# A change to a kernel

A Trainium2 kernel in raw Bass. Each change is traced through the code before it is run; then its result is given, and at the end why.

## The inputs

From the reference program:

~~~python
kernel_name = 'mk_gnn_ffn_d1_gnn_r8_b538a9'
_drawn_inputs = setup_inputs
def setup_inputs(seed: int=0):
    np.random.seed(seed)
    _w = jnp.asarray
    def _rec_inputs():
        import jax
        import jax.numpy as jnp
        _gk = jax.random.key(seed)
        x = -6.415e-05 + 1 * jax.random.normal(jax.random.fold_in(_gk, 1), (2500, 512), jnp.float32)
        src = jax.random.randint(jax.random.fold_in(_gk, 2), (80000,), 0, 2500, jnp.int32)
        dst = jax.random.randint(jax.random.fold_in(_gk, 3), (80000,), 0, 2500, jnp.int32)
        _o = jnp.argsort(dst, stable=True)
        src = src[_o]
        dst = dst[_o]
        return (x, src, dst)
    x, src, dst = _rec_inputs()
    def _L0_gnn_setup():
        import jax, jax.numpy as jnp
        import numpy as np
        N_NODES = 2500
        key = jax.random.key(seed)
        ks = jax.random.split(key, 6)
        d = 512
        E = 80000
        x = jax.random.normal(ks[0], (N_NODES, d), dtype=jnp.float32)
        edge_index = jax.random.randint(ks[1], (2, E), 0, N_NODES, dtype=jnp.int64)
        s = 1.0 / np.sqrt(d)
        W1 = jax.random.uniform(ks[2], (d, d), jnp.float32, -s, s)
        b1 = jax.random.uniform(ks[3], (d,), jnp.float32, -s, s)
        W2 = jax.random.uniform(ks[4], (d, d), jnp.float32, -s, s)
        b2 = jax.random.uniform(ks[5], (d,), jnp.float32, -s, s)
        return {'x': x, 'edge_index': edge_index, 'W1': W1, 'b1': b1, 'W2': W2, 'b2': b2}
    _L0_gnn_all = _L0_gnn_setup()
    _L0_gnn_in = {k: v for k, v in _L0_gnn_all.items() if k in ('W1', 'b1', 'W2', 'b2')}
    del _L0_gnn_all
    def _L0_ffn_setup():
        import jax, jax.numpy as jnp
        import numpy as np
        B, L, D, H, E, K = (8, 1024, 512, 256, 8, 2)
        SCALE = 0.02
        key = jax.random.key(seed)
        ks = jax.random.split(key, 6)
        return {'x': jax.random.normal(ks[0], (B, L, D), dtype=jnp.float32), 'Wg': jax.random.normal(ks[1], (D, E), dtype=jnp.float32) * SCALE, 'W1': jax.random.normal(ks[2], (E, D, H), dtype=jnp.float32) * SCALE, 'b1': jax.random.normal(ks[3], (E, H), dtype=jnp.float32) * SCALE, 'W2': jax.random.normal(ks[4], (E, H, D), dtype=jnp.float32) * SCALE, 'b2': jax.random.normal(ks[5], (E, D), dtype=jnp.float32) * SCALE}
    _L0_ffn_all = _L0_ffn_setup()
    _L0_ffn_in = {k: v for k, v in _L0_ffn_all.items() if k in ('Wg', 'W1', 'b1', 'W2', 'b2')}
    del _L0_ffn_all
    return {'x': x, 'src': src, 'dst': dst, 'L0_gnn_W1': _L0_gnn_in['W1'], 'L0_gnn_b1': _L0_gnn_in['b1'], 'L0_gnn_W2': _L0_gnn_in['W2'], 'L0_gnn_b2': _L0_gnn_in['b2'], 'L0_ffn_Wg': _L0_ffn_in['Wg'], 'L0_ffn_W1': _L0_ffn_in['W1'], 'L0_ffn_b1': _L0_ffn_in['b1'], 'L0_ffn_W2': _L0_ffn_in['W2'], 'L0_ffn_b2': _L0_ffn_in['b2']}
def setup_inputs(seed=0):
    import zlib
    import numpy as np
    out = dict(_drawn_inputs(seed))
    spreads = {}
    factors = {'L0_gnn_b1': 8.0, 'L0_gnn_b2': 3.601, 'L0_ffn_b1': 36.336, 'L0_ffn_b2': 6.562}
    for name, (base, spread) in spreads.items():
        noise = np.random.default_rng([zlib.crc32(name.encode()), seed]).standard_normal(out[name].shape)
        drawn = base * np.exp(spread * noise) if base else spread * noise
        out[name] = jnp.asarray(drawn.astype(out[name].dtype))
    for name, factor in factors.items():
        out[name] = (out[name] * factor).astype(out[name].dtype)
    return out
~~~

## The kernel

This version passes the check below. Parts that the changes do not touch are left out, as marked.

~~~python
from contextlib import ExitStack
import concourse.bass as bass
from concourse import mybir
F32 = mybir.dt.float32
F32R = mybir.dt.float32r
F16 = mybir.dt.float16
BF16 = mybir.dt.bfloat16
I32 = mybir.dt.int32
U32 = mybir.dt.uint32
ALU = mybir.AluOpType
ACT = mybir.ActivationFunctionType
AX = mybir.AxisListType
N, D, E = 2500, 512, 80000
P = 125
T = N // P
KC = D // 128
CH = 128
NCH = E // CH
CPP = NCH // P
W = 20
NW = N // W
MW = W * T
HW = W // 2
MH = MW // 2
KS = 4
SL = 2 * KS
FULL = 255
ROWS = 640
G = 5
GN = N // G
WG = NW // G
PARTS = 5
WP = WG // PARTS
TP = T // PARTS
LOOK = 3
RING = 4
NE, H, HC = 8, 256, 2
B = 256
NB = (2 * N + NE * (B - 1)) // B
MOST = -(-N // B)
SPREAD = 8
NT = 2 * (NB + 1)
PAD = 512
SCALE = 32768.0
XB = 3
CUTS = (slice(0, 112), slice(112, P))
FAR = -1.0e4
EPS = 1e-5
ROUND = 12582912.0
def gnn_moe(nc, x, src, dst, gW1, gb1, gW2, gb2, Wg, eW1, eb1, eW2, eb2, out):
    ctx = ExitStack()
    with ctx:
        def sem(name):
            return ctx.enter_context(nc.semaphore(name))
        def allocator(stack):
            return lambda name, shape, dt: stack.enter_context(nc.sbuf_tensor(name, shape, dt))
        edge_rows = nc.dram_tensor("edge_rows", [ROWS, 2 * CH], F32).ap()
        spans_d = nc.dram_tensor("spans_d", [2, NCH], F32).ap()
        xt_d = nc.dram_tensor("xt_d", [N, D], F32).ap()
        range_d = nc.dram_tensor("range_d", [1, 2 * NW + 1], I32).ap()
        counts_d = nc.dram_tensor("counts_d", [2, 128, T, N], BF16).ap()
# ... lines 62 to 74 left out
        sb = allocator(graph)
# ... lines 76 to 91 left out
        turned = ExitStack()
# ... lines 93 to 107 left out
        sb = allocator(early)
# ... lines 109 to 135 left out
        sb = allocator(late)
# ... lines 137 to 146 left out
        graph.close()
        ffn = ExitStack()
        sb = allocator(ffn)
        w_raw = sb("w_raw", [128, 2, 2, KC * H], F32)
        w1_hi, w1_lo, w2_hi, w2_lo = [], [], [], []
        for e in range(NE):
            if e == NE - 1:
# ... lines 154 to 157 left out
            for name, tensors, shape in (("w1_hi", w1_hi, [128, KC, H]), ("w1_lo", w1_lo, [128, KC, H]),
                                         ("w2_hi", w2_hi, [128, HC, D]), ("w2_lo", w2_lo, [128, HC, D])):
# ... lines 160 to 183 left out
        sb = allocator(route)
        before = sb("before", [P, P], F16)
# ... lines 186 to 208 left out
        sb = allocator(work)
# ... lines 210 to 221 left out
        psum = ctx.enter_context(nc.psum_tensor("psum", [128, 8, 512], F32))
        WIN, AGG, SM = 0, 2, 6
        names = (
# ... lines 225 to 230 left out
            "gate_taken top_ready topi_ready dve_step act_step pool_step "
            "spare_out x2_landed route_tables chosen_ready ranked slots_known at_tile_ready parts_ready spread_ready spread_done tokens_ready "
            "shifted_ready exp_ready score_parts score_spread targets_ready "
            "ew_in_a ew_in_b w_hi_ready w_lo_ready eb_in b2_in_a b2_in_b xg_in_a xg_in_b xg_in_c x_now_ready turned xT_hi_ready xT_ready up_done "
            "gelu_ready he_ready down_done y0_taken y1_taken y_scaled waits_known rows_free y_out_a y_out_b").split()
        S = {n: sem(n) for n in names}
        block = ctx.enter_context(nc.Block())
        x_tiles = x.rearrange("(p t) d -> p t d", t=T)
        x_in_sems = [S["x_in_a"], S["x_in_b"], S["x_in_c"], S["x_in_d"]]
        res_in = [S["res_in_" + c] for c in "abcd"]
        x2_out = [S["x2_out_" + c] for c in "abcd"]
        ew_in = [S["ew_in_a"], S["ew_in_b"]]
        xg_in = [S["xg_in_" + c] for c in "abc"]
        y_out = [S["y_out_a"], S["y_out_b"]]
        b2_in = [S["b2_in_a"], S["b2_in_b"]]
        def stepper(eng, s):
            count = [0]
            def step(ins):
                ins.then_inc(s, 1)
                count[0] += 1
                eng.wait_ge(s, count[0])
            return step
        def mlp1_chunks(part):
            return {0: (0, 1), 1: (2, 3)}.get(part, ())
        def mlp2_tiles(part):
            return {3: (0, 1), 4: (2, 3)}.get(part, ())
        @block.sync
        def _(sp):
# ... lines 259 to 269 left out
            for t in range(T):
                if t == 4:
# ... lines 272 to 279 left out
                    sp.wait_ge(S["spans_out"], 16)
                    sp.dma_start(spans_b[:], spans_d.rearrange("(o a) c -> o a c", o=1).broadcast_to([NW, 2, NCH])).then_inc(S["spans_in"], 16)
                if t >= 4:
                    sp.wait_ge(S["xn_ready"], t - 3)
# ... lines 284 to 304 left out
            def store(g, tiles):
                for q in tiles:
                    n = 4 * g + q
                    rows = slice(n * P, (n + 1) * P)
                    sp.wait_ge(S["xt_ready"], n + 1)
                    for cut in CUTS:
                        sp.dma_start(out[rows, :][cut], x2[cut, q]).then_inc(x2_out[q], 16)
                        sp.dma_start(xt_d[rows, :][cut], xt[cut, q]).then_inc(x2_out[q], 16)
            def group_counts(n, g):
                return counts[:, g % 2], counts_d[n, :, :, g * GN:(g + 1) * GN]
            def load_expert(e):
                if e >= 2:
                    sp.wait_ge(S["w_hi_ready"], e - 1)
                    sp.wait_ge(S["w_lo_ready"], e - 1)
                sp.dma_start(w_raw[:, e % 2, 0].rearrange("p (k h) -> p k h", k=KC),
                             eW1[e].rearrange("(k p) h -> p k h", p=128)).then_inc(ew_in[e % 2], 16)
                sp.dma_start(w_raw[:, e % 2, 1].rearrange("p (k h) -> p k h", k=HC),
                             eW2[e].rearrange("(k p) h -> p k h", p=128)).then_inc(ew_in[e % 2], 16)
            sp.dma_start(out[N:N + PAD, :], x[0:PAD, :]).then_inc(S["spare_out"], 16)
            for it in range(G + 1):
                if 0 <= it - 3:
                    store(it - 3, (2, 3))
# ... lines 327 to 336 left out
                        sp.wait_ge(S["counts_in"], 16 * (it + 1))
                    sp.sem_inc(S["counts_final"], 1)
            sp.wait_ge(S["agg_done"], G)
            load_expert(0)
            load_expert(1)
            store(G - 2, (2, 3))
            store(G - 1, range(4))
            load_expert(2)
            for q in range(4):
                sp.wait_ge(x2_out[q], 64 * G)
            sp.wait_ge(S["spare_out"], 16)
            sp.sem_inc(S["x2_landed"], 1)
            sp.wait_ge(S["gate_done"], T)
            sp.dma_start(eb1_col[:], eb1.rearrange("e (k p) -> p (e k)", p=128), allow_slow_non_contiguous=True).then_inc(S["eb_in"], 16)
            load_expert(3)
            load_expert(4)
            def load_bias(k):
                expert = sp.value_load(expert_i[0:1, k:k + 1], min_val=0, max_val=NE - 1)
                if k >= 2:
                    sp.wait_ge(S["y0_taken"], k)
                    sp.wait_ge(S["y1_taken"], k)
                sp.dma_start(b2_now[:, k % 2], eb2[bass.ds(expert, 1), :].broadcast_to([128, D])).then_inc(b2_in[k % 2], 16)
            def let_add(k):
                if k == 3:
                    sp.wait_ge(S["waits_known"], 1)
                if k >= 2:
                    sp.wait_ge(y_out[k % 2], 32 * (k // 2))
                if k in (1, 2):
                    sp.wait_ge(y_out[(k - 1) % 2], 32)
                elif k >= 3:
                    landed = sp.value_load(landed_i[0:1, k:k + 1], min_val=32, max_val=32 * NB)
                    sp.wait_ge(y_out[(k - 1) % 2], landed)
                sp.sem_inc(S["rows_free"], 1)
            sp.wait_ge(S["slots_known"], 1)
            sp.wait_ge(S["spread_done"], 1)
            load_bias(0)
            load_bias(1)
            load_expert(5)
            for k in range(NB):
                if k >= 1 and k + 1 < NB:
                    load_bias(k + 1)
                let_add(k)
                if k in (1, 3):
                    load_expert(6 + k // 2)
            for b in range(2):
                sp.wait_ge(y_out[b], 32 * ((NB + 1 - b) // 2))
        @block.gpsimd
        def _(pool):
# ... lines 385 to 413 left out
            def low_parts(a, b):
                for t in range(a, b):
                    pool.wait_ge(S["xn_hi_ready"], t + 1)
                    pool.tensor_tensor(xn_lo[:, t], xn[:, t % 2], xn_hi[:, t], ALU.subtract).then_inc(S["xn_lo_ready"], 1)
            low_parts(0, LOOK)
            pool.wait_ge(S["idx_ready"], 1)
# ... lines 420 to 425 left out
            for n, (hi, lo, s) in enumerate(((W1_hi, W1_lo, S["w1_in"]), (W2_hi, W2_lo, S["w2_in"]))):
                pool.wait_ge(s, 16)
                step(pool.tensor_copy(hi[:], W_raw[:]))
                pool.tensor_tensor(lo[:], W_raw[:], hi[:].bitcast(F32), ALU.subtract).then_inc(S["w_split"], 1)
            def split_low(e):
                pool.wait_ge(ew_in[e % 2], 32 * (e // 2 + 1))
                pool.wait_ge(S["w_hi_ready"], e + 1)
                pool.tensor_tensor(w1_lo[e][:], w_raw[:, e % 2, 0].rearrange("p (k h) -> p k h", k=KC), w1_hi[e][:].bitcast(F32), ALU.subtract)
                pool.tensor_tensor(w2_lo[e][:], w_raw[:, e % 2, 1].rearrange("p (k h) -> p k h", k=HC), w2_hi[e][:].bitcast(F32), ALU.subtract)\
                    .then_inc(S["w_lo_ready"], 1)
            pool.wait_ge(S["small_in"], 48)
            for g in range(G):
                for m in range(KC):
# ... lines 439 to 441 left out
                    pool.tensor_tensor(h1_lo[:, m], h1[:, m % 2], h1_hi[:, m].bitcast(F32), ALU.subtract)\
                        .then_inc(S["h1_split"], 1)
                for q in range(4):
                    pool.wait_ge(res_in[q], 32 * (g + 1))
                    pool.tensor_tensor(x_res[:, q], x_res[:, q], b2_row[:], ALU.add).then_inc(S["res_sum"], 1)
            for e in range(2):
                split_low(e)
            pool.wait_ge(S["mlp1_done"], 4 * G)
            pool.iota(iota_128[:], pattern=[[1, 128]], base=0, channel_multiplier=0, **small)
            pool.iota(iota_nt[:], pattern=[[1, NT]], base=0, channel_multiplier=0, **small)
            pool.iota(iota_n[:], pattern=[[0, 2], [1, T], [0, 2]], base=0, channel_multiplier=0, **small)
            pool.iota(iota_p[:], pattern=[[0, 1]], base=1, channel_multiplier=1, **small)
# ... lines 454 to 464 left out
            def gather(k):
                if k >= XB:
                    pool.wait_ge(S["x_now_ready"], k - XB + 1)
                for i in range(2):
                    pool.indirect_dma_start(out=xg[:, k % XB, i], out_offset=None, in_=xt_d[:, :],
                                            in_offset=bass.IndirectOffsetOnAxis(ap=token_i[:, 2 * k + i:2 * k + i + 1], axis=0)).then_inc(xg_in[k % XB], 16)
            def add_rows(k):
                pool.wait_ge(S["rows_free"], k + 1)
                for i in range(2):
                    pool.wait_ge(S["y_scaled"], 2 * k + i + 1)
                    pool.indirect_dma_start(out=out[:, :], in_=y[:, k % 2, i], in_offset=None,
                                            out_offset=bass.IndirectOffsetOnAxis(ap=target_i[:, 2 * k + i:2 * k + i + 1], axis=0),
                                            compute_op=ALU.add).then_inc(y_out[k % 2], 16)
            split_low(2)
            pool.wait_ge(S["x2_landed"], 1)
            pool.wait_ge(S["tokens_ready"], 1)
            for k in range(XB):
# ... lines 482 to 489 left out
        def _(act):
            step = stepper(act, S["act_step"])
            for n, (raw, s) in enumerate(((gW1, S["w1_in"]), (gW2, S["w2_in"]))):
# ... lines 493 to 495 left out
                if n == 0:
                    act.dma_start(Wg_sb[:], Wg.rearrange("(k p) e -> p k e", p=128)).then_inc(S["small_in"], 16)
                    act.dma_start(b1_col[:], gb1.rearrange("(k p) -> p k", p=128), allow_slow_non_contiguous=True).then_inc(S["small_in"], 16)
                    act.dma_start(b2_row[:], gb2.rearrange("(o n) -> o n", o=1).broadcast_to([P, D])).then_inc(S["small_in"], 16)
                    act.wait_ge(S["tables"], 2)
                    for t in range(T):
                        act.wait_ge(S["stats_ready"], t + 1)
                        act.activation(std1[:, t:t + 1], mv1[:, t, 1:2], ACT.Sqrt, bias=eps_t[0:P, 0:1]).then_inc(S["std_ready"], 1)
                        if t >= 1:
                            act.wait_ge(S["xn_ready"], t)
                            act.activation(xn_hi[:, t - 1], xn[:, (t - 1) % 2], ACT.Copy).then_inc(S["xn_hi_ready"], 1)
                    act.wait_ge(S["xn_ready"], T)
                    act.activation(xn_hi[:, T - 1], xn[:, (T - 1) % 2], ACT.Copy).then_inc(S["xn_hi_ready"], 1)
            act.wait_ge(S["small_in"], 48)
            def load_residual(g, q):
                if g >= 1:
                    act.wait_ge(S["x2_ready"], 4 * (g - 1) + q + 1)
                for cut in CUTS:
                    act.dma_start(x_res[cut, q], x[(4 * g + q) * P:(4 * g + q + 1) * P, :][cut]).then_inc(res_in[q], 16)
            def std2s(g, tiles):
                for q in tiles:
                    act.wait_ge(S["x2_ready"], 4 * g + q + 1)
                    act.activation(ln2[:, q % 2, 8:9], ln2[:, q % 2, 7:8], ACT.Sqrt, bias=eps_t[0:P, 0:1])\
                       .then_inc(S["std2_ready"], 1)
            def gate_rows(g, tiles):
                for q in tiles:
                    n = 4 * g + q
                    act.wait_ge(S["xt_turned"], n + 1)
                    if q == 0:
                        act.wait_ge(S["h1_split"], 4 * (g + 2))
                    if q >= 2:
                        act.wait_ge(S["gate_done"], n - 1)
                    act.activation(h1[:, q % 2], psum[:, SM + q % 2, 0:KC * P], ACT.Copy).then_inc(S["xt_T_ready"], 1)
            def last_gate_rows(g, q):
                n = 4 * g + q
                act.wait_ge(S["xt_turned"], n + 1)
                if g == G - 1:
                    act.wait_ge(S["gate_done"], n - 3)
                act.activation(gate_x[:, q], psum[:, WIN + q % 2, 0:KC * P], ACT.Copy).then_inc(S["xt_T_ready"], 1)
            def split_high(e):
                act.wait_ge(ew_in[e % 2], 32 * (e // 2 + 1))
                act.activation(w1_hi[e][:], w_raw[:, e % 2, 0].rearrange("p (k h) -> p k h", k=KC), ACT.Copy)
                act.activation(w2_hi[e][:], w_raw[:, e % 2, 1].rearrange("p (k h) -> p k h", k=HC), ACT.Copy).then_inc(S["w_hi_ready"], 1)
            def sums_high(g):
                act.wait_ge(S["agg_done"], g + 1)
                for c in range(KC):
                    if c == 0 and g >= 1:
                        act.wait_ge(S["mlp1_done"], 4 * g)
                    act.activation(hT_hi[:, c], psum[:, AGG + c, 0:GN], ACT.Copy).then_inc(S["hT_hi_ready"], 1)
            def relu(g, m, bank):
                act.wait_ge(S["mlp1_done"], 4 * g + m + 1)
                if 4 * g + m >= 2:
                    act.wait_ge(S["h1_split"], 4 * g + m - 1)
                if m < 2 and g >= 2:
                    act.wait_ge(S["gate_done"], 4 * (g - 1))
                if m == 0 and g >= 1:
                    act.wait_ge(S["mlp2_done"], 4 * g)
                for half in (h1[:, m % 2], h1_hi[:, m]):
                    ins = act.activation(half, psum[:, bank, 0:GN], ACT.Relu, bias=b1_col[:, m:m + 1])
                ins.then_inc(S["relu_ready"], 1)
            for it in range(G + 1):
                g = it - 2
                for part in range(PARTS):
# ... lines 559 to 566 left out
                    for j in range(WP):
                        if it < G:
# ... lines 569 to 573 left out
                            act.activation(counts[:, it % 2, :, place:place + W],
                                           psum[:, WIN + j % 2, 0:MW].rearrange("p (w h) -> p h w", w=W),
                                           ACT.Copy).then_inc(S["counts_ready"], 1)
                        if 0 <= it - 3 and (part, j) == (2, 2):
                            gate_rows(it - 3, (0, 1))
# ... lines 579 to 591 left out
                relu(G - 1, m, (WIN, WIN + 1, SM, SM + 1)[m])
            for q in range(4):
                last_gate_rows(G - 2, q)
            split_high(0)
            std2s(G - 1, (0,))
            split_high(1)
            std2s(G - 1, (1, 2))
            last_gate_rows(G - 1, 0)
            std2s(G - 1, (3,))
            for q in range(1, 4):
                last_gate_rows(G - 1, q)
            split_high(2)
            act.wait_ge(S["shifted_ready"], 1)
            act.activation(shifted[:], shifted[:], ACT.Exp)
            act.activation(share[:], share[:], ACT.Exp).then_inc(S["exp_ready"], 1)
# ... lines 607 to 611 left out
            act.wait_ge(S["at_tile_ready"], 1)
            act.activation(token_part[:, :, 0], at_tile[:], ACT.Copy, scale=iota_p[:]).then_inc(S["parts_ready"], 1)
            def turned_high(k):
                for i in range(2):
                    act.wait_ge(S["turned"], 2 * k + i + 1)
                    act.activation(xT_hi[:, :, i * 128:(i + 1) * 128], psum[:, i].rearrange("p (c n) -> p c n", c=KC), ACT.Copy)\
                       .then_inc(S["xT_hi_ready"], 1)
            def take_block(k):
                act.wait_ge(xg_in[k % XB], 32 * (k // XB + 1))
                if k >= 1:
                    act.wait_ge(S["turned"], 2 * k)
                act.activation(x_now[:], xg[:, k % XB], ACT.Copy).then_inc(S["x_now_ready"], 1)
            take_block(0)
            turned_high(0)
            take_block(1)
            act.wait_ge(S["eb_in"], 16)
            act.wait_ge(S["slots_known"], 1)
            act.wait_ge(S["targets_ready"], 1)
            for k in range(NB):
                expert = act.value_load(expert_i[0:1, k:k + 1], min_val=0, max_val=NE - 1)
                for m in range(HC):
                    act.wait_ge(S["up_done"], HC * k + m + 1)
                    if k >= 1:
                        act.wait_ge(S["he_ready"], HC * (k - 1) + m + 1)
                    act.activation(he[:, m], psum[:, 2 + m, 0:B], ACT.Gelu, bias=eb1_col[:, bass.ds(expert * HC + m, 1)])\
                       .then_inc(S["gelu_ready"], 1)
                turned_high(k + 1)
                if k + 2 <= NB:
                    take_block(k + 2)
                if k in (1, 3, 5):
                    split_high(5 + k // 2)
                for i, taken in enumerate((S["y0_taken"], S["y1_taken"])):
                    act.wait_ge(taken, k + 2)
                    act.activation(y[:, k % 2, i], y[:, k % 2, i], ACT.Copy, scale=slot_score[:, 2 * k + i:2 * k + i + 1])\
                       .then_inc(S["y_scaled"], 1)
        @block.vector
        def _(dve):
# ... lines 649 to 660 left out
            def normalise(t):
                dve.wait_ge(x_in_sems[t % 4], 32 * (t // 4 + 1))
                step(dve.bn_stats(stat1[:, t], x_in[:, t % 4]))
                dve.bn_aggr(mv1[:, t], stat1[:, t]).then_inc(S["stats_ready"], 1)
            def normalise_end(t):
                dve.wait_ge(S["std_ready"], t + 1)
                step(dve.reciprocal(rstd1[:, t:t + 1], std1[:, t:t + 1]))
                if t >= 2:
                    dve.wait_ge(S["xn_lo_ready"], t - 1)
                ins = dve.tensor_scalar(xn[:, t % 2], x_in[:, t % 4], mv1[:, t, 0:1], rstd1[:, t:t + 1],
                                        ALU.subtract, ALU.mult)
                ins.then_inc(S["xn_ready"], 1)
# ... lines 673 to 691 left out
            def take_rows(k):
                at = 256 * (k % 2)
                keys = psum[:, AGG + k // 2, at:at + NW].rearrange("p (w o) -> p w o", o=1)
                lows = psum[:, AGG + k // 2, at + 128:at + 128 + NW].rearrange("p (w o) -> p w o", o=1)
                base = win_base[:, k // KS].rearrange("p (w o) -> p w o", o=1)
                dve.tensor_tensor(key_w[:, :, k], keys.broadcast_to([128, NW, 2]), base.broadcast_to([128, NW, 2]), ALU.subtract)
                dve.tensor_copy(lo_w[:, :, k], lows.broadcast_to([128, NW, 2])).then_inc(S["rows_used"], 1)
            for t in range(T):
                normalise(t)
# ... lines 701 to 714 left out
            with dve.If(flag > 0):
# ... lines 716 to 736 left out
                with dve.Fori(0, NW) as w:
# ... lines 738 to 751 left out
                    dve.wait_ge(S["gen_half"], w + 1)
                    dve.tensor_tensor(gen_counts[:, 1], window_sum, gen_counts[:, 0], ALU.subtract).then_inc(S["gen_split"], 1)
                dve.wait_ge(S["gen_stored"], NW + 1)
            def one_hots(w):
                if w >= RING:
                    dve.wait_ge(S["win_done"], w - RING + 1)
                for hot, iota, value, width in ((hot_key, iota_key, key_w, MH), (hot_lo, iota_lo, lo_w, 128)):
                    shape = [128, SL, width // 2, 2]
                    ins = dve.tensor_tensor(hot[:, w % RING].rearrange("p s (n two) -> p s n two", two=2),
                                            iota[:].rearrange("p (o n two) -> p o n two", o=1, two=2).broadcast_to(shape),
                                            value[:, w].rearrange("p s (o two) -> p s o two", o=1).broadcast_to(shape),
                                            ALU.is_equal)
                ins.then_inc(S["hot_ready"], 1)
            def split_sums(g):
                if g == 0:
                    dve.wait_ge(S["w_split"], 2)
                for c in range(KC):
                    dve.wait_ge(S["hT_hi_ready"], 4 * g + c + 1)
                    dve.tensor_tensor(hT_lo[:, c], psum[:, AGG + c, 0:GN], hT_hi[:, c].bitcast(F32), ALU.subtract)\
                       .then_inc(S["hT_ready"], 1)
            def residual(g, q):
                n = 4 * g + q
                bank = AGG + q if g == G - 1 else SM + q % 2
                dve.wait_ge(S["mlp2_done"], n + 1)
                dve.wait_ge(S["res_sum"], n + 1)
                if g >= 1:
                    dve.wait_ge(x2_out[q], 64 * g)
                step(dve.tensor_tensor(x2[:, q], psum[0:P, bank, :], x_res[:, q], ALU.add))
                step(dve.bn_stats(ln2[:, q % 2, 0:6], x2[:, q]))
                dve.bn_aggr(ln2[:, q % 2, 6:8], ln2[:, q % 2, 0:6]).then_inc(S["x2_ready"], 1)
            def residual_end(g, q):
                n = 4 * g + q
                dve.wait_ge(S["std2_ready"], n + 1)
                if g >= 1:
                    dve.wait_ge(S["xt_turned"], n - 3)
                step(dve.reciprocal(ln2[:, q % 2, 9:10], ln2[:, q % 2, 8:9]))
                dve.tensor_scalar(xt[:, q], x2[:, q], ln2[:, q % 2, 6:7], ln2[:, q % 2, 9:10],
                                  ALU.subtract, ALU.mult).then_inc(S["xt_ready"], 1)
            def gate_take(g, tiles):
                base = WIN if g >= G - 2 else SM
                for q in tiles:
                    n = 4 * g + q
                    dve.wait_ge(S["gate_done"], n + 1)
                    dve.tensor_copy(logits[:, n], psum[0:P, base + q % 2, 0:NE]).then_inc(S["gate_taken"], 1)
                for q in tiles:
                    n = 4 * g + q
                    dve.wait_ge(S["gate_taken"], n + 1)
                    dve.max(top[:, n], logits[:, n]).then_inc(S["top_ready"], 1)
                for q in tiles:
                    n = 4 * g + q
                    dve.wait_ge(S["top_ready"], n + 1)
                    dve.max_index(topi[:, n], top[:, n], logits[:, n]).then_inc(S["topi_ready"], 1)
# ... lines 804 to 836 left out
                residual_end(G - 1, q)
            for q in range(4):
                gate_take(G - 1, (q,))
            def over(ap, shape):
                return ap.broadcast_to(shape)
            dve.wait_ge(S["topi_ready"], T)
            step(dve.tensor_copy(topf[:], topi[:, :, 0:2].rearrange("p n c -> p c n")))
            experts = iota_e[:].rearrange("p (o e) -> p o e", o=1).broadcast_to([P, T, NE])
# ... lines 845 to 872 left out
            step(dve.tensor_scalar(dest_tile[:], dest_tile[:], ROUND, ROUND, ALU.add, ALU.subtract))
            def twice(ap):
                return ap.rearrange("p (n o) -> p n o", o=1).broadcast_to([P, 2 * T, 2])
            def pairs(ap):
                return ap.rearrange("p n (s two) -> p n s two", two=2)
            def row_pairs(ap, rows):
                return ap.rearrange("p (o s two) -> p o s two", o=1, two=2).broadcast_to([P, rows, ap.shape[-1] // 2, 2])
            def pair_over(ap, rows, width):
                return ap.rearrange("p n (o two) -> p n o two", o=1).broadcast_to([P, rows, width // 2, 2])
            dve.tensor_copy(dest_tile16[:], twice(dest_tile[:]))
# ... lines 883 to 896 left out
            step(dve.tensor_scalar(expert_f[:], expert_f[:], float(NE - 1), None, ALU.min))
            dve.tensor_copy(expert_i[:], expert_f[:])
            dve.tensor_copy(end_i[:], block_end[0:1]).then_inc(S["slots_known"], 1)
            dve.wait_ge(S["spread_done"], 1)
            step(dve.tensor_copy(token_low[:], psum[:, 2, 0:NT]))
            step(dve.scalar_tensor_tensor(token_f[:], psum[:, 2, NT:2 * NT], float(P), token_low[:], ALU.mult, ALU.add))
            dve.tensor_scalar(token_i[:], token_f[:], 1.0, 0.0, ALU.subtract, ALU.max).then_inc(S["tokens_ready"], 1)
            dve.wait_ge(S["exp_ready"], 1)
            step(dve.tensor_reduce(total[:], shifted[:], AX.X, ALU.add))
# ... lines 906 to 923 left out
            def turned_low(k):
                for i in range(2):
                    dve.wait_ge(S["xT_hi_ready"], 2 * k + i + 1)
                    part = slice(i * 128, (i + 1) * 128)
                    dve.tensor_tensor(xT_lo[:, :, part], psum[:, i].rearrange("p (c n) -> p c n", c=KC),
                                      xT_hi[:, :, part].bitcast(F32), ALU.subtract).then_inc(S["xT_ready"], 1)
            def split_low_here(e):
                dve.wait_ge(ew_in[e % 2], 32 * (e // 2 + 1))
                dve.wait_ge(S["w_hi_ready"], e + 1)
                dve.wait_ge(S["w_lo_ready"], e)
                dve.tensor_tensor(w1_lo[e][:], w_raw[:, e % 2, 0].rearrange("p (k h) -> p k h", k=KC), w1_hi[e][:].bitcast(F32), ALU.subtract)
                dve.tensor_tensor(w2_lo[e][:], w_raw[:, e % 2, 1].rearrange("p (k h) -> p k h", k=HC), w2_hi[e][:].bitcast(F32), ALU.subtract)\
                   .then_inc(S["w_lo_ready"], 1)
            split_low_here(3)
            split_low_here(4)
            turned_low(0)
            dve.wait_ge(S["score_spread"], 1)
            step(dve.tensor_scalar(score_low[:], psum[:, 6, NT:2 * NT], 1.0 / SCALE, None, ALU.mult))
# ... lines 942 to 945 left out
            for k in range(NB):
                for m in range(HC):
                    dve.wait_ge(S["gelu_ready"], HC * k + m + 1)
                    if k >= 1:
                        dve.wait_ge(S["down_done"], 2 * k)
                    step(dve.tensor_copy(he_hi[:, m], he[:, m]))
                    dve.tensor_tensor(he_lo[:, m], he[:, m], he_hi[:, m].bitcast(F32), ALU.subtract).then_inc(S["he_ready"], 1)
                turned_low(k + 1)
                if k in (1, 3, 5):
                    split_low_here(5 + k // 2)
                dve.wait_ge(b2_in[k % 2], 16 * (k // 2 + 1))
                if k >= 2:
                    dve.wait_ge(y_out[k % 2], 32 * (k // 2))
# ... lines 959 to 962 left out
        def _(pe):
# ... lines 964 to 997 left out
            def window(w, j):
                free = {0: w, 1: w - 1}.get(j, w - 1)
                if free > 0:
                    pe.wait_ge(S["counts_ready"], free)
                pe.wait_ge(S["hot_ready"], w + 1)
                for k in range(SL):
                    a = k // KS
                    mm(psum[:, WIN + j % 2, a * MH:(a + 1) * MH], hot_lo[:, w % RING, k], hot_key[:, w % RING, k],
                       start=(k == 0), stop=False)
                mm(psum[:, WIN + j % 2, 0:MW:T + 1], self_row[:, 127 - w:255 - w], self_cols[:, 0:MW:T + 1],
                   start=False, stop=True).then_inc(S["win_done"], 1)
# ... lines 1009 to 1053 left out
            def mlp2(g, q):
                bank = AGG + q if g == G - 1 else SM + q % 2
                if q == 0:
                    pe.wait_ge(S["h1_split"], 4 * (g + 1))
                    pe.wait_ge(S["w_split"], 2)
                if g < G - 1:
# ... lines 1060 to 1070 left out
            def gate_turn(g, tiles):
                for q in tiles:
                    n = 4 * g + q
                    pe.wait_ge(S["xt_ready"], n + 1)
                    if q >= 2:
                        pe.wait_ge(S["gate_taken"], n - 1)
                    else:
                        pe.wait_ge(S["relu_ready"], 4 * (g + 1) + q + 3)
                    for c in range(KC):
                        ins = pe.transpose(psum[:, SM + q % 2, c * P:(c + 1) * P], xt[:, q, c * 128:(c + 1) * 128], ident[0:P, 0:P])
                    ins.then_inc(S["xt_turned"], 1)
            def gate(g, tiles):
                for q in tiles:
                    n = 4 * g + q
                    pe.wait_ge(S["xt_T_ready"], n + 1)
                    for c in range(KC):
                        ins = mm(psum[0:P, SM + q % 2, 0:NE], h1[:, q % 2, c * P:(c + 1) * P], Wg_sb[:, c],
                                 start=(c == 0), stop=(c == KC - 1))
                    ins.then_inc(S["gate_done"], 1)
            def last_gate_turn(g, q):
                n = 4 * g + q
                pe.wait_ge(S["xt_ready"], n + 1)
                if g == G - 2 and q < 2:
                    pe.wait_ge(S["relu_ready"], 4 * (G - 1) + q + 1)
                else:
                    pe.wait_ge(S["gate_taken"], n - 1)
                for c in range(KC):
                    ins = pe.transpose(psum[:, WIN + q % 2, c * P:(c + 1) * P], xt[:, q, c * 128:(c + 1) * 128], ident[0:P, 0:P])
                ins.then_inc(S["xt_turned"], 1)
            def last_gate(g, q):
                n = 4 * g + q
                pe.wait_ge(S["xt_T_ready"], n + 1)
                for c in range(KC):
                    ins = mm(psum[0:P, WIN + q % 2, 0:NE], gate_x[:, q, c * P:(c + 1) * P], Wg_sb[:, c],
                             start=(c == 0), stop=(c == KC - 1))
                ins.then_inc(S["gate_done"], 1)
# ... lines 1107 to 1155 left out
            def turn(k):
                pe.wait_ge(S["x_now_ready"], k + 1)
                for i in range(2):
                    for c in range(KC):
                        ins = pe.transpose(psum[:, i, c * 128:(c + 1) * 128], x_now[:, i, c * 128:(c + 1) * 128], ident[:])
                    ins.then_inc(S["turned"], 1)
# ... lines 1162 to 1199 left out
                    pe.sem_inc(S["up_done"], HC)
                    pe.wait_ge(S["x_now_ready"], k + 2)
                    pe.sem_inc(S["turned"], 2)
# ... lines 1203 to 1206 left out
_INS = ["x", "src", "dst", "L0_gnn_W1", "L0_gnn_b1", "L0_gnn_W2", "L0_gnn_b2",
        "L0_ffn_Wg", "L0_ffn_W1", "L0_ffn_b1", "L0_ffn_W2", "L0_ffn_b2"]
def kernel(**inputs):
# ... lines 1210 to 1214 left out
    for name in _INS:
        a = _np.ascontiguousarray(inputs[name])
        arrays[f"in_{name}"] = a
        args.append(nc.dram_tensor(f"in_{name}", a.shape, mybir.dt.from_np(a.dtype), kind="ExternalInput").ap())
    args.append(nc.dram_tensor("out_x", (N + PAD, D), F32, kind="ExternalOutput").ap())
# ... lines 1220 to 1223 left out
~~~

## The check

Each version is built for the chip and then run in the instruction-level simulator with its race detector on. The run must end, and the outputs must be finite and agree with the reference within bounds. A version can fail by a data race, a semaphore race, a deadlock, NaN or inf, wrong values, a read of memory that it has not written, or a refusal by the build. The simulator fills memory that was never written with NaN and refuses most reads of bytes that still belong to an earlier tile. The race detector takes semaphore waits and drains, with what follows from them, as order. Queue order serves between TensorE's matmuls and transposes, except in the row-tile case below; on another engine it does not order a compute instruction's write after an earlier compute instruction's read, whatever the distance. It also counts as data races, when nothing orders them, two engines on one PSUM bank and 32-partition quadrant, reads included; two matmuls from different row tiles of one tiling mode into one bank and quadrant; and two Pool instructions in which different Q7 cores both read or both write the same 16 partitions, the cores being counted from each operand's start partition. A wait on an engine's compute instruction covers its earlier compute instructions. Most reads of SBUF or PSUM bytes last written under another tensor's name are refused, padding included.

## Change 1, to the kernel above

~~~diff
--- before.py
+++ after.py
@@ -43,6 +43,7 @@
 PAD = 512
 SCALE = 32768.0
 XB = 3
+RAWS = 3
 CUTS = (slice(0, 112), slice(112, P))
 FAR = -1.0e4
 EPS = 1e-5
@@ -147,7 +148,7 @@
         graph.close()
         ffn = ExitStack()
         sb = allocator(ffn)
-        w_raw = sb("w_raw", [128, 2, 2, KC * H], F32)
+        w_raw = sb("w_raw", [128, RAWS, 2, KC * H], F32)
         w1_hi, w1_lo, w2_hi, w2_lo = [], [], [], []
         for e in range(NE):
             if e == NE - 1:
@@ -231,7 +232,7 @@
             "gate_taken top_ready topi_ready dve_step act_step pool_step "
             "spare_out x2_landed route_tables chosen_ready ranked slots_known at_tile_ready parts_ready spread_ready spread_done tokens_ready "
             "shifted_ready exp_ready score_parts score_spread targets_ready "
-            "ew_in_a ew_in_b w_hi_ready w_lo_ready eb_in b2_in_a b2_in_b xg_in_a xg_in_b xg_in_c x_now_ready turned xT_hi_ready xT_ready up_done "
+            "ew_in_a ew_in_b ew_in_c w1_hi_ready w_hi_ready w_lo_ready eb_in b2_in_a b2_in_b xg_in_a xg_in_b xg_in_c x_now_ready turned xT_hi_ready xT_ready up_done "
             "gelu_ready he_ready down_done y0_taken y1_taken y_scaled waits_known rows_free y_out_a y_out_b").split()
         S = {n: sem(n) for n in names}
         block = ctx.enter_context(nc.Block())
@@ -239,7 +240,7 @@
         x_in_sems = [S["x_in_a"], S["x_in_b"], S["x_in_c"], S["x_in_d"]]
         res_in = [S["res_in_" + c] for c in "abcd"]
         x2_out = [S["x2_out_" + c] for c in "abcd"]
-        ew_in = [S["ew_in_a"], S["ew_in_b"]]
+        ew_in = [S["ew_in_" + c] for c in "abc"]
         xg_in = [S["xg_in_" + c] for c in "abc"]
         y_out = [S["y_out_a"], S["y_out_b"]]
         b2_in = [S["b2_in_a"], S["b2_in_b"]]
@@ -313,14 +314,13 @@
             def group_counts(n, g):
                 return counts[:, g % 2], counts_d[n, :, :, g * GN:(g + 1) * GN]
             def load_expert(e):
-                if e >= 2:
-                    sp.wait_ge(S["w_hi_ready"], e - 1)
-                    sp.wait_ge(S["w_lo_ready"], e - 1)
-                sp.dma_start(w_raw[:, e % 2, 0].rearrange("p (k h) -> p k h", k=KC),
-                             eW1[e].rearrange("(k p) h -> p k h", p=128)).then_inc(ew_in[e % 2], 16)
-                sp.dma_start(w_raw[:, e % 2, 1].rearrange("p (k h) -> p k h", k=HC),
-                             eW2[e].rearrange("(k p) h -> p k h", p=128)).then_inc(ew_in[e % 2], 16)
-            sp.dma_start(out[N:N + PAD, :], x[0:PAD, :]).then_inc(S["spare_out"], 16)
+                if e >= RAWS:
+                    sp.wait_ge(S["w_hi_ready"], e - RAWS + 1)
+                    sp.wait_ge(S["w_lo_ready"], e - RAWS + 1)
+                sp.dma_start(w_raw[:, e % RAWS, 0].rearrange("p (k h) -> p k h", k=KC),
+                             eW1[e].rearrange("(k p) h -> p k h", p=128)).then_inc(ew_in[e % RAWS], 16)
+                sp.dma_start(w_raw[:, e % RAWS, 1].rearrange("p (k h) -> p k h", k=HC),
+                             eW2[e].rearrange("(k p) h -> p k h", p=128)).then_inc(ew_in[e % RAWS], 16)
             for it in range(G + 1):
                 if 0 <= it - 3:
                     store(it - 3, (2, 3))
@@ -337,19 +337,18 @@
                         sp.wait_ge(S["counts_in"], 16 * (it + 1))
                     sp.sem_inc(S["counts_final"], 1)
             sp.wait_ge(S["agg_done"], G)
-            load_expert(0)
-            load_expert(1)
+            for e in range(RAWS):
+                load_expert(e)
             store(G - 2, (2, 3))
             store(G - 1, range(4))
-            load_expert(2)
+            for e in range(RAWS, 2 * RAWS):
+                load_expert(e)
             for q in range(4):
                 sp.wait_ge(x2_out[q], 64 * G)
             sp.wait_ge(S["spare_out"], 16)
             sp.sem_inc(S["x2_landed"], 1)
             sp.wait_ge(S["gate_done"], T)
             sp.dma_start(eb1_col[:], eb1.rearrange("e (k p) -> p (e k)", p=128), allow_slow_non_contiguous=True).then_inc(S["eb_in"], 16)
-            load_expert(3)
-            load_expert(4)
             def load_bias(k):
                 expert = sp.value_load(expert_i[0:1, k:k + 1], min_val=0, max_val=NE - 1)
                 if k >= 2:
@@ -371,13 +370,12 @@
             sp.wait_ge(S["spread_done"], 1)
             load_bias(0)
             load_bias(1)
-            load_expert(5)
+            load_expert(6)
+            load_expert(7)
             for k in range(NB):
                 if k >= 1 and k + 1 < NB:
                     load_bias(k + 1)
                 let_add(k)
-                if k in (1, 3):
-                    load_expert(6 + k // 2)
             for b in range(2):
                 sp.wait_ge(y_out[b], 32 * ((NB + 1 - b) // 2))
         @block.gpsimd
@@ -428,10 +426,9 @@
                 step(pool.tensor_copy(hi[:], W_raw[:]))
                 pool.tensor_tensor(lo[:], W_raw[:], hi[:].bitcast(F32), ALU.subtract).then_inc(S["w_split"], 1)
             def split_low(e):
-                pool.wait_ge(ew_in[e % 2], 32 * (e // 2 + 1))
                 pool.wait_ge(S["w_hi_ready"], e + 1)
-                pool.tensor_tensor(w1_lo[e][:], w_raw[:, e % 2, 0].rearrange("p (k h) -> p k h", k=KC), w1_hi[e][:].bitcast(F32), ALU.subtract)
-                pool.tensor_tensor(w2_lo[e][:], w_raw[:, e % 2, 1].rearrange("p (k h) -> p k h", k=HC), w2_hi[e][:].bitcast(F32), ALU.subtract)\
+                pool.tensor_tensor(w1_lo[e][:], w_raw[:, e % RAWS, 0].rearrange("p (k h) -> p k h", k=KC), w1_hi[e][:].bitcast(F32), ALU.subtract)
+                pool.tensor_tensor(w2_lo[e][:], w_raw[:, e % RAWS, 1].rearrange("p (k h) -> p k h", k=HC), w2_hi[e][:].bitcast(F32), ALU.subtract)\
                     .then_inc(S["w_lo_ready"], 1)
             pool.wait_ge(S["small_in"], 48)
             for g in range(G):
@@ -444,9 +441,10 @@
                 for q in range(4):
                     pool.wait_ge(res_in[q], 32 * (g + 1))
                     pool.tensor_tensor(x_res[:, q], x_res[:, q], b2_row[:], ALU.add).then_inc(S["res_sum"], 1)
-            for e in range(2):
+            for e in range(RAWS):
                 split_low(e)
             pool.wait_ge(S["mlp1_done"], 4 * G)
+            pool.wait_ge(S["h1_split"], 4 * G)
             pool.iota(iota_128[:], pattern=[[1, 128]], base=0, channel_multiplier=0, **small)
             pool.iota(iota_nt[:], pattern=[[1, NT]], base=0, channel_multiplier=0, **small)
             pool.iota(iota_n[:], pattern=[[0, 2], [1, T], [0, 2]], base=0, channel_multiplier=0, **small)
@@ -475,7 +473,6 @@
                     pool.indirect_dma_start(out=out[:, :], in_=y[:, k % 2, i], in_offset=None,
                                             out_offset=bass.IndirectOffsetOnAxis(ap=target_i[:, 2 * k + i:2 * k + i + 1], axis=0),
                                             compute_op=ALU.add).then_inc(y_out[k % 2], 16)
-            split_low(2)
             pool.wait_ge(S["x2_landed"], 1)
             pool.wait_ge(S["tokens_ready"], 1)
             for k in range(XB):
@@ -532,10 +529,14 @@
                 if g == G - 1:
                     act.wait_ge(S["gate_done"], n - 3)
                 act.activation(gate_x[:, q], psum[:, WIN + q % 2, 0:KC * P], ACT.Copy).then_inc(S["xt_T_ready"], 1)
+            def split_high_up(e):
+                act.wait_ge(ew_in[e % RAWS], 32 * (e // RAWS + 1))
+                act.activation(w1_hi[e][:], w_raw[:, e % RAWS, 0].rearrange("p (k h) -> p k h", k=KC), ACT.Copy).then_inc(S["w1_hi_ready"], 1)
+            def split_high_down(e):
+                act.activation(w2_hi[e][:], w_raw[:, e % RAWS, 1].rearrange("p (k h) -> p k h", k=HC), ACT.Copy).then_inc(S["w_hi_ready"], 1)
             def split_high(e):
-                act.wait_ge(ew_in[e % 2], 32 * (e // 2 + 1))
-                act.activation(w1_hi[e][:], w_raw[:, e % 2, 0].rearrange("p (k h) -> p k h", k=KC), ACT.Copy)
-                act.activation(w2_hi[e][:], w_raw[:, e % 2, 1].rearrange("p (k h) -> p k h", k=HC), ACT.Copy).then_inc(S["w_hi_ready"], 1)
+                split_high_up(e)
+                split_high_down(e)
             def sums_high(g):
                 act.wait_ge(S["agg_done"], g + 1)
                 for c in range(KC):
@@ -592,15 +593,13 @@
                 relu(G - 1, m, (WIN, WIN + 1, SM, SM + 1)[m])
             for q in range(4):
                 last_gate_rows(G - 2, q)
-            split_high(0)
-            std2s(G - 1, (0,))
-            split_high(1)
-            std2s(G - 1, (1, 2))
+            for e in range(RAWS):
+                split_high(e)
+            std2s(G - 1, (0, 1, 2))
             last_gate_rows(G - 1, 0)
             std2s(G - 1, (3,))
             for q in range(1, 4):
                 last_gate_rows(G - 1, q)
-            split_high(2)
             act.wait_ge(S["shifted_ready"], 1)
             act.activation(shifted[:], shifted[:], ACT.Exp)
             act.activation(share[:], share[:], ACT.Exp).then_inc(S["exp_ready"], 1)
@@ -638,8 +637,8 @@
                 turned_high(k + 1)
                 if k + 2 <= NB:
                     take_block(k + 2)
-                if k in (1, 3, 5):
-                    split_high(5 + k // 2)
+                if k < 6:
+                    (split_high_up, split_high_down)[k % 2](5 + k // 2)
                 for i, taken in enumerate((S["y0_taken"], S["y1_taken"])):
                     act.wait_ge(taken, k + 2)
                     act.activation(y[:, k % 2, i], y[:, k % 2, i], ACT.Copy, scale=slot_score[:, 2 * k + i:2 * k + i + 1])\
@@ -837,8 +836,15 @@
                 residual_end(G - 1, q)
             for q in range(4):
                 gate_take(G - 1, (q,))
-            def over(ap, shape):
-                return ap.broadcast_to(shape)
+            def split_low_up(e):
+                dve.wait_ge(S["w1_hi_ready"], e + 1)
+                dve.tensor_tensor(w1_lo[e][:], w_raw[:, e % RAWS, 0].rearrange("p (k h) -> p k h", k=KC), w1_hi[e][:].bitcast(F32), ALU.subtract)
+            def split_low_down(e):
+                dve.wait_ge(S["w_hi_ready"], e + 1)
+                if e == RAWS:
+                    dve.wait_ge(S["w_lo_ready"], RAWS)
+                dve.tensor_tensor(w2_lo[e][:], w_raw[:, e % RAWS, 1].rearrange("p (k h) -> p k h", k=HC), w2_hi[e][:].bitcast(F32), ALU.subtract)\
+                   .then_inc(S["w_lo_ready"], 1)
             dve.wait_ge(S["topi_ready"], T)
             step(dve.tensor_copy(topf[:], topi[:, :, 0:2].rearrange("p n c -> p c n")))
             experts = iota_e[:].rearrange("p (o e) -> p o e", o=1).broadcast_to([P, T, NE])
@@ -897,6 +903,7 @@
             step(dve.tensor_scalar(expert_f[:], expert_f[:], float(NE - 1), None, ALU.min))
             dve.tensor_copy(expert_i[:], expert_f[:])
             dve.tensor_copy(end_i[:], block_end[0:1]).then_inc(S["slots_known"], 1)
+            split_low_up(3)
             dve.wait_ge(S["spread_done"], 1)
             step(dve.tensor_copy(token_low[:], psum[:, 2, 0:NT]))
             step(dve.scalar_tensor_tensor(token_f[:], psum[:, 2, NT:2 * NT], float(P), token_low[:], ALU.mult, ALU.add))
@@ -927,15 +934,9 @@
                     part = slice(i * 128, (i + 1) * 128)
                     dve.tensor_tensor(xT_lo[:, :, part], psum[:, i].rearrange("p (c n) -> p c n", c=KC),
                                       xT_hi[:, :, part].bitcast(F32), ALU.subtract).then_inc(S["xT_ready"], 1)
-            def split_low_here(e):
-                dve.wait_ge(ew_in[e % 2], 32 * (e // 2 + 1))
-                dve.wait_ge(S["w_hi_ready"], e + 1)
-                dve.wait_ge(S["w_lo_ready"], e)
-                dve.tensor_tensor(w1_lo[e][:], w_raw[:, e % 2, 0].rearrange("p (k h) -> p k h", k=KC), w1_hi[e][:].bitcast(F32), ALU.subtract)
-                dve.tensor_tensor(w2_lo[e][:], w_raw[:, e % 2, 1].rearrange("p (k h) -> p k h", k=HC), w2_hi[e][:].bitcast(F32), ALU.subtract)\
-                   .then_inc(S["w_lo_ready"], 1)
-            split_low_here(3)
-            split_low_here(4)
+            split_low_down(3)
+            split_low_up(4)
+            split_low_down(4)
             turned_low(0)
             dve.wait_ge(S["score_spread"], 1)
             step(dve.tensor_scalar(score_low[:], psum[:, 6, NT:2 * NT], 1.0 / SCALE, None, ALU.mult))
@@ -951,8 +952,8 @@
                     step(dve.tensor_copy(he_hi[:, m], he[:, m]))
                     dve.tensor_tensor(he_lo[:, m], he[:, m], he_hi[:, m].bitcast(F32), ALU.subtract).then_inc(S["he_ready"], 1)
                 turned_low(k + 1)
-                if k in (1, 3, 5):
-                    split_low_here(5 + k // 2)
+                if 1 <= k < 7:
+                    (split_low_down, split_low_up)[k % 2](5 + (k - 1) // 2)
                 dve.wait_ge(b2_in[k % 2], 16 * (k // 2 + 1))
                 if k >= 2:
                     dve.wait_ge(y_out[k % 2], 32 * (k // 2))
~~~

### Trace

1. The hunks in order.
 - `RAWS = 3` is new, and `w_raw` grows from 2 to 3 raw slots.
 - Names `ew_in_c` and `w1_hi_ready` are added, and `ew_in` has three entries.
 - SP: `load_expert` uses slot `e % RAWS`. The line `sp.dma_start(out[N:N + PAD, :], x[0:PAD, :]).then_inc(S["spare_out"], 16)` is removed.
 - SP: loads 0..2 come first, 3..5 follow the stores, and 6 and 7 follow `load_bias(1)`.
 - Pool: `split_low` drops its `ew_in` wait, runs for e = 0..2, and the late `split_low(2)` goes. A wait on `h1_split` of 4 * G is added.
 - Act: `split_high` is cut in two halves, with `w1_hi_ready` on the first. Experts 5..7 are split over k = 0..5.
 - DVE: `over` is removed. `split_low_up` and `split_low_down` replace `split_low_here`, with up(3) moved after `slots_known`.

2. Space and names. `w_raw` has 2 * KC * H = 2048 fp32 per slot, 8 KiB per partition, so the growth is 8 KiB. The total cannot be formed, because many allocations are left out. The semaphore count rises by two; the full list is partly left out as well. `e % RAWS` gives 0, 1, 2, 0, 1, 2, 0, 1, all inside the new dimension.

3. Raw slot reuse. Does load 3 overwrite slot 0 too early? It waits `w_hi_ready` >= 1 and `w_lo_ready` >= 1. Act raises the first after its `w2_hi[0]` copy, which a wait treats as covering the earlier `w1_hi[0]` copy. Pool raises the second on its second subtraction for expert 0. Load 5 waits for 3 and 3. Load 6 waits for 4 and 4, where the fourth low increment is DVE's `split_low_down(3)`. Load 7 waits for 5 and 5. The last raw reader of each slot is named by its wait.

4. `w_lo_ready` has two incrementing engines, Pool for 0..2 and DVE for 3..7. Can a wait be met by a mix? `split_low_down(3)` has `if e == RAWS: dve.wait_ge(S["w_lo_ready"], RAWS)`, so DVE's first increment follows Pool's third. Later DVE increments come in one engine's order. This closes.

5. Dropped `ew_in` waits. Pool's `split_low(e)` waits `w_hi_ready` >= e + 1. Act raised that only after `act.wait_ge(ew_in[e % RAWS], 32 * (e // RAWS + 1))`, so the data has landed by transitivity. For e = 3 the count is 64 on `ew_in_a`; loads 0 and 3 give 32 each, and load 3 starts only after expert 0 was consumed. `split_low_up(e)` waits `w1_hi_ready` >= e + 1, behind the same Act wait. Both orders hold.

6. Act's order. For k = 0: up(5); k = 1: down(5); k = 2: up(6); 3: down(6); 4: up(7); 5: down(7). DVE: k = 1 indexes `[1]`, which is `split_low_up(5)`; k = 2 is down(5); k = 3 up(6); k = 4 down(6); k = 5 up(7); k = 6 down(7). Each DVE half comes one trip behind its Act half. Where Act splits experts 3 and 4 is not printed (lines 607 to 611 or nearby), so whether up(3) can stall DVE before something Act needs is not judged.

7. Pool's extra wait: `pool.wait_ge(S["h1_split"], 4 * G)`. Pool itself increments `h1_split` once per (g, m), 5 * 4 = 20 times, all issued before. It is met, and it orders the iotas after those subtractions.

8. The removed `spare_out` DMA. Which waits went with it? None. SP still has, after the x2 stores:
 `sp.wait_ge(S["spare_out"], 16)`
 `sp.sem_inc(S["x2_landed"], 1)`
 Is there another increment? No added line in the diff mentions `spare_out`. Could an unprinted line raise it? The unprinted lines are the same in both versions. If one of them also raised it by 16, the old wait for 16 could have been met by either of two DMAs, a race that the passing version would likely have been charged with, unless something ordered them; and the wait by itself would then not vouch for the spare rows. So the removed DMA was the one source, and the semaphore stays at 0.

9. What follows. SP stops at `sp.wait_ge(S["spare_out"], 16)` once `x2_out[q]` reaches 64 * 5 = 320 each. `x2_landed` is never raised. Pool stops at `pool.wait_ge(S["x2_landed"], 1)` before the first `gather(0)`, so `xg_in_a` never reaches 32. Act's `take_block(0)` waits there: `act.wait_ge(xg_in[k % XB], 32 * (k // XB + 1))`. PE's `turn(0)` waits `x_now_ready` >= 1. SP also never issues the `eb1_col` load or `load_bias(0)`, so `b2_in` stays 0. No engine can raise `spare_out`, so no schedule gets past it.

10. The other consequence: rows N..N+511 of `out` would also lack their initial contents, and an accumulating add into them would read unwritten DRAM. The stop in step 9 comes before any `add_rows`, so that is not reached.

11. Does anything else fail before this? `def over` is gone; its users, if any, would lie in left-out lines, and the printed `experts = ... .broadcast_to([P, T, NE])` calls the method directly. A missing name would stop the build, but no printed line uses it. The earlier part up to SP's stop uses loads 0..5, checked in step 3: load 5 waits for Pool's `split_low(2)`, which stands before any `x2_landed` wait, and for Act's `split_high(2)`, which stands before `last_gate_rows(G - 1, 0)`. Act's splits 0..2 need loads 0..2, issued after `agg_done` without waits. No cycle and no unordered access is found there.

12. Weighing. The certain fault is the wait on `spare_out` left without its increment: SP, then Pool, Act and PE stop on every schedule. The remaining possibility ahead of it is the build stopping on an unseen use of `over` or on space, for which nothing printed speaks. The forecast is a hang.

Verdict before the run: it deadlocks (chance of passing: 4 in 100).

### Result

The version deadlocked.

~~~text
DeadlockException: Deadlock detected!
simulate(): machine quiescent with 17 timeline(s) still parked — deadlock:
  core 0 I-1322: parked on SemWait { wait: SyncWait { sync_type: semaphore, id: 182, ant_name: Some("x2_landed"), wait_mode: sem_ge_imm, wait_value: Some(1), wait_reg: None }, receive_overhead_ns: 8 }
  core 0 I-2391: parked on SemWait { wait: SyncWait { sync_type: semaphore, id: 182, ant_name: Some("x2_landed"), wait_mode: sem_ge_imm, wait_value: Some(1), wait_reg: None }, receive_overhead_ns: 4 }
  core 0 I-368: parked on SemWait { wait: SyncWait { sync_type: semaphore, id: 181, ant_name: Some("spare_out"), wait_mode: sem_ge_imm, wait_value: Some(16), wait_reg: None }, receive_overhead_ns: 0 }
  core 0 I-4620: parked on SemWait { wait: SyncWait { sync_type: semaphore, id: 182, ant_name: Some("x2_landed"), wait_mode: sem_ge_imm, wait_value: Some(1), wait_reg: None }, receive_overhead_ns: 7 }
[cut]
~~~

## Trying a fix

Step 8 of the trace found this fault. The message, which is cut, parks I-368 on `spare_out` for 16, an increment that the removed DMA alone supplied; three other timelines are parked on `x2_landed` for 1. A repair can restore that DMA, which also fills the spare rows.

~~~diff
--- before.py
+++ after.py
@@ -322,4 +322,5 @@
                 sp.dma_start(w_raw[:, e % RAWS, 1].rearrange("p (k h) -> p k h", k=HC),
                              eW2[e].rearrange("(k p) h -> p k h", p=128)).then_inc(ew_in[e % RAWS], 16)
+            sp.dma_start(out[N:N + PAD, :], x[0:PAD, :]).then_inc(S["spare_out"], 16)
             for it in range(G + 1):
                 if 0 <= it - 3:
~~~

The DMA waits for nothing and gives `spare_out` its 16, so SP can raise `x2_landed`; the spare rows land before any `add_rows`. The three raw slots and the loads stay as changed. The risk is a fault behind the stop: where Act splits experts 3 and 4 is not printed, and the larger `w_raw` shifts later tensors over memory whose last users are partly unprinted. The printed waits speak for a pass. Chance of passing: 77 in 100.

The patched version passed the check.

The run confirms that the missing DMA was the whole fault under this check, and that the space, the semaphore count and the removed `over` do no harm; it was not run on a chip. The patch cures the fault: it restores the increment and the copy at their old place, adds no further order and gives up only the change's removal of that line. Any place on SP before the `spare_out` wait that runs exactly once would serve as well.

## Why change 1 failed

A wait whose only increment has been deleted can never be met; the rule follows from the code and the message. Before the change, the copy's own `then_inc` met the wait, and `x2_landed` then vouched for the spare rows as well.

A chip would hang too: the same program has no source for the count, and the Trainium skill's page on debugging hangs names an unsatisfiable semaphore wait as a usual cause. Not run on a chip.

The trace in hindsight. The forecast was right, and for the real cause. Step 8 decided it by asking what still waits on the semaphore of the removed DMA; step 9 followed SP's stop to Pool.

Step 8 holds, and so does step 9's stop of SP. Recounted: 320 for `x2_out` (64 per tile, five groups), 64 on `ew_in_a` for expert 3, 20 for `h1_split`.

Step 8's "one source" was an inference about left-out lines; the parked wait confirms it. Step 9's places for the other stops are less certain. The message parks three different instructions on `x2_landed`, while the printed code has one wait on it, Pool's, so the other waits stand in left-out lines. An engine may stop at one of these before it reaches the line that step 9 names; the printed part of the message does not show Act on `xg_in_a` or PE on `x_now_ready`. The doubts over space, semaphore count and `over` are settled: the patched version keeps those changes and passes. Step 10's unfilled rows were not reached, and the patched version fills them.

To carry over. When a change moves or deletes a DMA, look up the semaphore in its `then_inc` and check that every wait kept on it still has an increment, above all in a large diff about other buffers.
